# A change to a kernel

A Trainium2 kernel in raw Bass. Each change is traced through the code before it is run; then its result is given, and at the end why.

## The inputs

From the reference program:

~~~python
kernel_name = 'mk_xattn_seq_d2_seqx_r8_7bf2e2'
~~~

The reference program's inputs, by name, type and shape:

~~~text
x: float32 [4, 512, 160]
ctx_768: float32 [4, 77, 96]
L0_xattn_Wq: float32 [160, 160]
L0_xattn_Wk: float32 [96, 160]
L0_xattn_Wv: float32 [96, 160]
L0_xattn_Wq_ca: float32 [4, 160]
L0_xattn_Wk_ca: float32 [96, 160]
L0_xattn_Wv_ca: float32 [96, 160]
L0_xattn_Wout: float32 [160, 160]
L0_xattn_b_out: float32 [160]
L1_xattn_g1: float32 [160]
L1_xattn_be1: float32 [160]
L1_xattn_wq1: float32 [160, 1280]
L1_xattn_wk1: float32 [160, 1280]
L1_xattn_wv1: float32 [160, 1280]
L1_xattn_wo1: float32 [1280, 160]
L1_xattn_bo1: float32 [160]
L1_xattn_g2: float32 [160]
L1_xattn_be2: float32 [160]
L1_xattn_wq2: float32 [160, 1280]
L1_xattn_wk2: float32 [96, 1280]
L1_xattn_wv2: float32 [96, 1280]
L1_xattn_wo2: float32 [1280, 160]
L1_xattn_bo2: float32 [160]
L1_xattn_g3: float32 [160]
L1_xattn_be3: float32 [160]
L1_xattn_w_ff1: float32 [160, 1280]
L1_xattn_b_ff1: float32 [1280]
L1_xattn_w_ff2: float32 [640, 160]
L1_xattn_b_ff2: float32 [160]
~~~

## The kernel

This version passes the check below. Parts that the changes do not touch are left out, as marked.

~~~python
from contextlib import ExitStack
import numpy as np
import concourse.bass as bass
from concourse import mybir
F32 = mybir.dt.float32
F32R = mybir.dt.float32r
ALU = mybir.AluOpType
ACT = mybir.ActivationFunctionType
AX_X = mybir.AxisListType.X
B, S, D = 4, 512, 160
P = 128
QT = S // P
DT = D - P
SK, CTX = 77, 96
NCA = 4
SE = SK - NCA
H0, HD0, HP = 8, 20, 32
G = H0 * HP // P
HG = H0 // G
H1, HD = 20, 64
INNER = H1 * HD
# ... lines 22 to 29 left out
        self.sem = ctx.enter_context(nc.semaphore(name))
        self.per, self.credit, self.step = per, credit, step
    def at(self, b, k):
        return (b * self.per + (k + 1) + self.credit) * self.step
# ... lines 34 to 40 left out
        sb = lambda n, s, d=F32: ctx.enter_context(nc.sbuf_tensor(name + n, s, d))
# ... lines 42 to 44 left out
        self.hi, self.lo, self.tail = sb("y_hi", [P, S], F32R), sb("y_lo", [P, S], F32R), sb("y_tail", [3 * DT, S], F32R)
# ... lines 46 to 63 left out
class Norm:
    def __init__(self, store, i, gain, shift):
        self.before, self.gain, self.shift = i * B, gain, shift
        self.x, self.hat, self.full, self.full_tail = store.x, store.hat, store.full, store.full_tail
        self.hi, self.lo, self.tail, self.stats = store.hi, store.lo, store.tail, store.stats
# ... lines 69 to 93 left out
    def deviations(self, pool, b):
        pool.wait_ge(self.s_moments.sem, self.s_moments.at(self.before + b, QT - 1))
        pool.tensor_tensor(self.veps[:], self.moments[:, :, 1], self.eps[:], ALU.add).then_inc(self.s_veps.sem, 1)
        pool.wait_ge(self.s_veps.sem, self.s_veps.at(self.before + b, 0))
        pool.tensor_tensor(self.rstd[:], self.veps[:], self.half[:], ALU.pow).then_inc(self.s_rstd.sem, 1)
    def standardize(self, dve, b):
        dve.wait_ge(self.s_rstd.sem, self.s_rstd.at(self.before + b, 0))
        dve.wait_ge(self.s_turned.sem, self.s_turned.at(self.before + b, -1))
        for q in range(QT):
            dve.tensor_scalar(self.hat[:, q, :], self.x[:, bass.ds(b * QT + q, 1), :].rearrange("p a d -> p (a d)"),
                              self.moments[:, q, 0:1], self.rstd[:, q:q + 1], ALU.subtract, ALU.mult).then_inc(self.s_hat.sem, 1)
# ... lines 105 to 129 left out
    def round(self, act, b, operands_free):
        operands_free(act)
        hi, _, tail = self.operands(b)
        act.wait_ge(self.s_full.sem, self.s_full.at(self.before + b, 0))
        act.copy(hi[:], self.full[:]).then_inc(self.s_hi.sem, 1)
        act.wait_ge(self.s_full.sem, self.s_full.at(self.before + b, 1))
        act.copy(tail[0:DT, :], self.full_tail[:]).then_inc(self.s_hi.sem, 1)
        act.copy(tail[2 * DT:3 * DT, :], self.full_tail[:]).then_inc(self.s_hi.sem, 1)
# ... lines 138 to 140 left out
    def remainder(self, dve, b, operands_free):
        operands_free(dve)
        hi, lo, tail = self.operands(b)
        dve.wait_ge(self.s_hi.sem, self.s_hi.at(self.before + b, 0))
        dve.tensor_tensor(lo[:], self.full[:], hi[:].bitcast(F32), ALU.subtract).then_inc(self.s_lo.sem, 1)
        dve.wait_ge(self.s_hi.sem, self.s_hi.at(self.before + b, 1))
        dve.tensor_tensor(tail[DT:2 * DT, :], self.full_tail[:], tail[0:DT, :].bitcast(F32), ALU.subtract).then_inc(self.s_lo.sem, 1)
# ... lines 148 to 156 left out
    def project_tokens(self, pe, bank, w, c0, q, n=P):
# ... lines 158 to 161 left out
        return pe.matmul(bank, self.tail[:, t], w.tail[:, c], start=False, stop=True)
class Overlaid:
    def __init__(self, main, tail):
        self.main, self.tail = main, tail
class Split:
    LOADS, ROUNDED, REST = 4, 2, 2
    def __init__(self, ctx, nc, name):
        sb = lambda n, s: ctx.enter_context(nc.sbuf_tensor(name + n, s, F32R))
        self.hi, self.lo, self.tail = sb("hi", [P, INNER]), sb("lo", [P, INNER]), sb("tail", [3 * DT, INNER])
    @staticmethod
    def load(sp, w, raw, loaded):
        sp.dma_start(raw.main[:, :], w[0:P, :]).then_inc(loaded, 16)
        for r in range(3):
            sp.dma_start(raw.tail[r * DT:(r + 1) * DT, :], w[P:D, :]).then_inc(loaded, 16)
# ... lines 176 to 185 stand in the diff
    LEAD = 2
    V_BUF = (0, 1, 2, 0, 1)
# ... lines 188 to 192 left out
    def over(step, b, j, n, more, *rest):
        if j < n:
            step(b, j, *rest)
        elif more:
            step(b + 1, j - n, *rest)
    with ExitStack() as ctx:
        sb = lambda n, s, d=F32: ctx.enter_context(nc.sbuf_tensor("sa_" + n, s, d))
# ... lines 200 to 209 left out
        b_scores, b_turn, b_out, b_proj = [banks.pair(0), banks.pair(2)], banks[4:6], banks[6], banks[7]
# ... lines 211 to 229 left out
        s_o = sig("out_projected", 2, 2)
        s_bias = sig("bias_added", 1)
        s_x = sig("x_updated", 2, 2)
        def following(b, more):
            return (ln, b + 1, b + 1) if more else (next_ln, b + 1, 0)
        def wait_turned_copied(eng, b, u, e):
            s = s_evac_act if e == 1 else s_evac
            eng.wait_ge(s.sem, s.at(b, u))
        @block.tensor
        def _(pe):
# ... lines 240 to 260 left out
            def scores(b, u):
# ... lines 262 to 267 left out
                for i, (a, c) in enumerate(((0, 0), (1, 0), (0, 1))):
                    for e in range(2):
                        rows = slice(e * HD, (e + 1) * HD)
# ... lines 271 to 273 left out
            def turns(b, u):
# ... lines 275 to 277 left out
                for e in range(2):
                    if u == 0:
                        pe.wait_ge(s_x.sem, s_x.at(b, e - 2))
# ... lines 281 to 296 left out
            def project_out(q, first, end):
                for j in range(first, end):
                    last = pe.matmul(b_turn[q // 2][:, q % 2 * D:(q % 2 + 1) * D], att[:, j, q * P:(q + 1) * P],
                                     w_o[:, j, :], start=(j == 0), stop=(j == NPAIR - 1))
                return last
# ... lines 302 to 317 left out
            def batch(b, more):
                for d in range(ND):
# ... lines 320 to 325 left out
                    if d == TURN_MAIN:
                        norm.turn_main(pe, nb, ident, b_proj, lambda: pe.wait_ge(s_klo.sem, s_klo.at(b, d // 2 + 2)))
                    if d == TURN_TAIL:
                        norm.turn_tail(pe, nb, ident, b_proj, lambda: pe.wait_ge(s_klo.sem, s_klo.at(b, d // 2 + 2)))
# ... lines 330 to 346 left out
                for q in range(1, QT):
                    last = project_out(q, 0, NPAIR)
                    if q % 2 == 1:
                        last.then_inc(s_o.sem, 1)
            over_batches(pe, batch)
        @block.scalar
        def _(act):
            for s in (s_exp, s_att, s_evac_act):
                act.sem_inc(s.sem, s.credit)
            def operands_free(b):
                def wait(eng):
                    eng.wait_ge(s_k.sem, s_k.at(b, -1))
# ... lines 359 to 363 left out
            def round_k(b, j, bank=b_proj):
                act.wait_ge(s_k.sem, s_k.at(b, j))
                act.copy(k_parts[:, j % 2, 0, :], bank).then_inc(s_khi.sem, 1)
# ... lines 367 to 374 left out
            def copy_att(b, j):
                act.wait_ge(s_pv.sem, s_pv.at(b, QT * j + QT - 1))
                act.wait_ge(s_o.sem, s_o.at(b, -1))
                act.copy(att[:, j, :], b_out).then_inc(s_att.sem, 1)
            def copy_turned(b, u):
                act.wait_ge(s_turn.sem, s_turn.at(b, 2 * u + 1))
                act.wait_ge(s_pv.sem, s_pv.at(b, u - 2))
                act.copy(turned[:, u % 2, 1, :], b_turn[1]).then_inc(s_evac_act.sem, 1)
# ... lines 383 to 413 left out
        def _(dve):
            for s in (s_qlo, s_klo, s_vsb, s_evac, s_x):
                dve.sem_inc(s.sem, s.credit)
            def operands_free(b):
                def wait(eng):
                    eng.wait_ge(s_k.sem, s_k.at(b, -1))
                return wait
            def rest_q(b, j, bank=b_proj):
                dve.wait_ge(s_qhi.sem, s_qhi.at(b, j))
                dve.scalar_tensor_tensor(out=q_parts[:, j % 2, 1, :], in0=bank, scalar=SCALE1, in1=q_parts[:, j % 2, 0, :].bitcast(F32),
                                         op0=ALU.mult, op1=ALU.subtract).then_inc(s_qlo.sem, 1)
            def rest_k(b, j, bank=b_proj):
                dve.wait_ge(s_khi.sem, s_khi.at(b, j))
                dve.tensor_tensor(k_parts[:, j % 2, 1, :], bank, k_parts[:, j % 2, 0, :].bitcast(F32), ALU.subtract).then_inc(s_klo.sem, 1)
# ... lines 428 to 441 left out
            def update(b):
                for half in range(2):
                    dve.wait_ge(s_o.sem, s_o.at(b, half))
                    if half == 0:
                        dve.wait_ge(s_bias.sem, s_bias.at(b, 0))
                    xt = x[:, bass.ds(b * QT + 2 * half, 2), :].rearrange("p a d -> p (a d)")
                    dve.tensor_tensor(xt, b_turn[half][:, 0:2 * D], xt, ALU.add).then_inc(s_x.sem, 1)
# ... lines 449 to 488 left out
        def _(pool):
# ... lines 490 to 496 left out
            def add_bias(b):
                pool.wait_ge(ln.s_hat.sem, ln.s_hat.at(ln.before + b, QT - 1))
                xt = x[:, bass.ds(b * QT, QT), :]
                pool.tensor_tensor(xt, xt, bias_o[:].unsqueeze(1).broadcast_to([P, QT, D]), ALU.add).then_inc(s_bias.sem, 1)
# ... lines 501 to 503 left out
            def batch(b, more):
                for d in range(ND):
# ... lines 506 to 510 left out
                        norm.deviations(pool, nb)
                    if more and d == LN_AT + 2:
# ... lines 513 to 523 stand in the diff
        self.s_dve = ctx.enter_context(nc.semaphore("ad_turn_bank_copied_dve"))
    @staticmethod
# ... lines 526 to 546 stand in the diff
        return item[0] in ("x", "probs") and item[2] == 1
    def bank(self, banks, item):
# ... lines 549 to 553 left out
    def wait_made(self, eng, item):
        eng.wait_ge(self.s_made, self.items.index(item) + 1)
    def copied(self, item):
        return self.s_dve if Turns.by_vector(item) else self.s_act
    def wait_copied(self, eng, item):
        same = [i for i in self.items if Turns.by_vector(i) == Turns.by_vector(item)]
        eng.wait_ge(self.copied(item), same.index(item) + 1)
def adapter(nc, t, x, ident, ctx_t, banks, splits, raws, later, last, next_ln):
    w = lambda n: t["L0_xattn_" + n]
    with ExitStack() as ctx:
        sb = lambda n, s, d=F32: ctx.enter_context(nc.sbuf_tensor("ad_" + n, s, d))
        sig = lambda n, per=1, credit=0, step=1: Signal(ctx, nc, "ad_" + n, per, credit, step)
# ... lines 566 to 573 stand in the diff
        wk, wv, wk_ca, wv_ca = (sb(n, [CTX, H0, HP]) for n in ("wk", "wv", "wk_ca", "wv_ca"))
        wq_ca = sb("wq_ca", [NCA, H0, HP])
        b_o = sb("b_out", [P, D])
        expand = sb("expand", [CTX, S])
# ... lines 578 to 584 stand in the diff
        k_all = sb("k_all", [P, G, B * SK])
        k_diag = sb("k_diag", [P, 2, G, HG, SE])
        k2_diag = sb("k2_diag", [P, B, G, HG, NCA])
        v_all = sb("v_all", [SE, B, HC])
        v2_t = sb("v2_t", [P, G, B, H0, NCA])
        v2_out = sb("v2_out", [P, D])
        probs = sb("probs", [P, 2, G, HG, SE])
        turned = sb("turned", [SE, 2, G, HG * P])
        probs1 = sb("probs1", [CTX, 4, S])
        turned1 = sb("turned1", [P, HG, QT, CTX])
        hs1 = sb("hs1", [P, G, CTX])
# ... lines 596 to 602 stand in the diff
        columns = lambda c: slice(c * (INNER // B), (c + 1) * (INNER // B))
        chunks = {3 + n: divmod(n, B) for n in range(B * len(splits))}
        flat = lambda tile: tile.rearrange("p a b -> p (a b)")
        ring = Turns(ctx, nc, NU, DELTA)
# ... lines 607 to 612 stand in the diff
        s_zero_pad = ctx.enter_context(nc.semaphore("ad_pad_cleared"))
        s_rounded = sig("weights_rounded", 2)
        s_rest = sig("weights_rest", 2)
# ... lines 616 to 633 left out
        s_pv1 = sig("products1_made", G)
# ... lines 635 to 652 left out
        s_heads = sig("heads_copied")
        s_o = sig("out_projected")
        s_x = sig("x_updated")
# ... lines 656 to 658 left out
        def _(sp):
            rows = t["ctx_768"]
# ... lines 661 to 663 left out
            sp.dma_start(ident[:], t["ident"]).then_inc(s_ident, 16)
            sp.dma_start(context[:], rows.rearrange("b k c -> k b c")).then_inc(s_ctx, 16)
            sp.dma_start(tokens[:], rows[:, SE:SK, :].rearrange("b k c -> k b c")).then_inc(s_ctx, 16)
# ... lines 667 to 669 left out
            for tile, name in ((wq_ca, "Wq_ca"), (wk, "Wk"), (wk_ca, "Wk_ca"), (wv_ca, "Wv_ca"), (wv, "Wv")):
                sp.dma_start(tile[:, :, 0:HD0], by_head(w(name))).then_inc(s_w, 16)
            sp.wait_ge(s_zero, 7)
            for h in range(H0):
                sp.dma_start(wq[to(h), h // HG, :, 0:HD0], by_head(w("Wq")[h * HD0:(h + 1) * HD0, :])).then_inc(s_wq, 16)
            sp.dma_start(x[:, QT:, :], tiles[:, QT:, :]).then_inc(s_xrest, 16)
            for h in range(H0):
                sp.dma_start(wo[to(h), h // HG, :], w("Wout")[h * HD0:(h + 1) * HD0, :]).then_inc(s_wo, 16)
            sp.dma_start(b_o[:], w("b_out").unsqueeze(0).broadcast_to([P, D])).then_inc(s_wo, 16)
# ... lines 679 to 683 left out
            sp.wait_ge(s_rest.sem, s_rest.at(len(chunks) - 1, 1))
# ... lines 685 to 689 left out
        def _(pe):
            next_ln.start_tensor(pe)
            def turn_x(b, g):
                item = ("x", b, g)
                pe.wait_ge(s_pad.sem, s_pad.at(b, 0))
# ... lines 695 to 701 stand in the diff
                pe.wait_ge(s_wq, 16 * H0)
                for k in range(G):
                    ring.wait_copied(pe, ("x", b, k))
                ring.wait_free(pe, item)
                for k in range(G):
                    last = pe.matmul(ring.bank(banks, item), flat(wq[:, k, g * HG:(g + 1) * HG, :]), x_t[:, b % 2, k, :],
                                     start=(k == 0), stop=(k == G - 1))
                last.then_inc(ring.s_made, 1)
            def scores1(s):
                b, p = divmod(s, NP)
                if p == 0:
                    for g in range(G):
                        ring.wait_copied(pe, ("x", b, g))
                if s == 0:
                    pe.wait_ge(s_q1.sem, s_q1.at(0, 0))
                    pe.wait_ge(s_v2t.sem, s_v2t.at(0, G - 1))
                else:
                    pe.wait_ge(s_exp1.sem, s_exp1.at(s - 1, 1))
                for e in range(2):
                    g, j = divmod(2 * p + e, HG)
                    rows = slice(j * HP, (j + 1) * HP)
                    last = pe.matmul(banks[e][0:CTX, :], q1[rows, g, b, :], x_t[rows, b % 2, g, :], start=True, stop=True)
                last.then_inc(s_s1.sem, 1)
            def turn_probs1(s, e):
# ... lines 726 to 728 left out
                for k in range(QT):
                    last = pe.transpose(ring.bank(banks, item)[:, k * CTX:(k + 1) * CTX],
                                        probs1[:, (2 * s + e) % 4, k * P:(k + 1) * P], ident[0:CTX, 0:CTX])
                last.then_inc(ring.s_made, 1)
            def products1(b, g):
                ring.wait_copied(pe, ("probs1", b * NP + 2 * g + 1, 1))
                if b == 0 and g == 0:
                    pe.wait_ge(s_v.sem, s_v.at(0, 1))
                if b > 0 and g == 0:
# ... lines 738 to 744 stand in the diff
                pe.wait_ge(s_hs1.sem, s_hs1.at(b, 0))
                for g in range(G):
                    for k in range(G):
                        last = pe.matmul(b_token[:, g * CTX:(g + 1) * CTX], flat(wq[:, k, g * HG:(g + 1) * HG, :]), hs1[:, k, :],
                                         start=(k == 0), stop=(k == G - 1))
                last.then_inc(s_q2p.sem, 1)
            def scores2(b):
                pe.wait_ge(s_q2.sem, s_q2.at(b, 0))
                pe.wait_ge(s_k2.sem, s_k2.at(0, b))
                for g in range(G):
                    last = pe.matmul(b_token[0:CTX, g * HG * NCA:(g + 1) * HG * NCA], q2[:, g, :],
                                     k2_diag[:, b, g, :, :].rearrange("p h k -> p (h k)"), start=True, stop=True)
                last.then_inc(s_s2.sem, 1)
            def expand_probs2(b):
# ... lines 759 to 762 left out
                pe.matmul(ring.bank(banks, item)[b * HT:(b + 1) * HT, :], flat(probs2[:]), expand[:], start=True, stop=True).then_inc(ring.s_made, 1)
# ... lines 764 to 771 left out
            def scores(u):
                b, q = divmod(u, QT)
                if q == 0:
                    for g in range(G):
                        ring.wait_copied(pe, ("queries", b, g))
# ... lines 777 to 779 left out
                for g in range(G):
                    last = pe.matmul(b_small[:, g, 0:HG * SE], q_t[:, b % 2, g, q * P:(q + 1) * P],
                                     k_diag[:, b % 2, g, :, :].rearrange("p h k -> p (h k)"), start=True, stop=True)
                last.then_inc(s_s.sem, 1)
            def turn_probs(u, g):
# ... lines 785 to 787 left out
                for j in range(HG):
                    last = pe.transpose(ring.bank(banks, item)[0:SE, j * P:(j + 1) * P], probs[:, u % 2, g, j, :], ident[:])
                last.then_inc(ring.s_made, 1)
            def products(u):
# ... lines 792 to 799 stand in the diff
                        last = pe.matmul(b_out[j * HP:(j + 1) * HP, g * P:(g + 1) * P], v_all[:, b, h * HP:(h + 1) * HP],
                                         turned[:, u % 2, g, j * P:(j + 1) * P], start=True, stop=True)
                last.then_inc(s_pv.sem, 1)
# ... lines 803 to 814 stand in the diff
                last = pe.transpose(b_token[0:CTX, b * SK:(b + 1) * SK], context[:, b, :], ident[0:SK, 0:SK])
            last.then_inc(s_cturn.sem, 1)
            for g in range(G):
                turn_x(0, g)
            pe.wait_ge(s_w, 16 * N_W)
            for g in range(G):
                last = pe.matmul(b_small[:, g, 0:B * CTX], flat(wq_ca[:, g * HG:(g + 1) * HG, :]), flat(tokens[:]), start=True, stop=True)
            last.then_inc(s_q1p.sem, 1)
            pe.wait_ge(s_ct.sem, s_ct.at(0, 0))
            for g in range(G):
                cols = slice(g * HG, (g + 1) * HG)
                own_tokens = ctx_t[:, :, SE:SK]
                pe.matmul(b_s1[:, g, 0:NK], flat(wk[:, cols, :]), ctx_t[:, :, 0:SE], start=True, stop=True)
# ... lines 828 to 833 stand in the diff
                if b % 2 == 1:
                    last.then_inc(s_vp.sem, 1)
# ... lines 836 to 850 stand in the diff
                    turn_probs(u - 1, 0)
# ... lines 852 to 878 stand in the diff
            def copy_turned1(s, e):
# ... lines 880 to 882 left out
                if p % 2 == 0 and e == 0 and s > 0:
                    act.wait_ge(s_pv1.sem, s_pv1.at(b, p // 2 - 1))
                act.copy(turned1[:, (2 * p + e) % HG, :, :].rearrange("p k c -> p (k c)"), ring.bank(banks, item)[:, 0:QT * CTX]).then_inc(ring.s_act, 1)
            def exp1(s, e):
                if e == 0:
                    act.wait_ge(s_max1.sem, s_max1.at(s, 0))
                if s >= 2:
                    ring.wait_made(act, ("probs1", s - 2, e))
                i = (2 * s + e) % 4
                act.activation(probs1[:, i, :], banks[e][0:CTX, :], ACT.Exp, bias=negmax1[:, i:i + 1], accum_out=total1[:, i:i + 1]).then_inc(s_exp1.sem, 1)
# ... lines 893 to 896 left out
            def copy_turned(u):
# ... lines 898 to 900 left out
                    act.wait_ge(s_pv.sem, s_pv.at(u - 2, 0))
# ... lines 902 to 910 stand in the diff
                if b >= 2:
                    act.wait_ge(s_s.sem, s_s.at((b - 2) * QT + QT - 1, 0))
                act.activation(q_t[:, b % 2, g, :], ring.bank(banks, item), ACT.Copy, scale=SCALE0).then_inc(ring.s_act, 1)
            def copy_x(b):
                item = ("x", b, 0)
                ring.wait_made(act, item)
                if b >= 2:
                    act.wait_ge(s_s1.sem, s_s1.at((b - 2) * NP + NP - 1, 0))
                    ring.wait_made(act, ("queries", b - 2, 1))
                act.copy(x_t[:, b % 2, 0, :], ring.bank(banks, item)).then_inc(ring.s_act, 1)
            def copy_hs1(b):
                act.wait_ge(s_pv1.sem, s_pv1.at(b, 1))
                if b > 0:
                    act.wait_ge(s_q2p.sem, s_q2p.at(b - 1, 0))
                act.copy(flat(hs1[:]), b_token[:, 0:G * CTX]).then_inc(s_hs1.sem, 1)
            def copy_q2(b):
# ... lines 927 to 929 left out
                act.activation(flat(q2[:]), b_token[:, 0:G * CTX], ACT.Copy, scale=SCALE0).then_inc(s_q2.sem, 1)
            def exp2(b):
                act.wait_ge(s_sub2.sem, s_sub2.at(b, 0))
                act.activation(flat(probs2[:]), flat(probs2[:]), ACT.Exp).then_inc(s_exp2.sem, 1)
            def copy_expanded(b):
                item = ("expanded", b, 0)
                rows = slice(b * HT, (b + 1) * HT)
                ring.wait_made(act, item)
                act.copy(probs2x[rows, :], ring.bank(banks, item)[rows, :]).then_inc(ring.s_act, 1)
            act.wait_ge(s_cturn.sem, s_cturn.at(0, 0))
            act.copy(ctx_t[:].rearrange("p b k -> p (b k)"), b_token[0:CTX, 0:B * SK]).then_inc(s_ct.sem, 1)
# ... lines 941 to 946 stand in the diff
            for s in range(SLOTS):
                b, k = divmod(s, QT)
                u = s - DELTA
# ... lines 950 to 953 left out
                if 1 <= s <= NU:
                    copy_turned1(s - 1, 0)
# ... lines 956 to 962 stand in the diff
                    copy_q2(b - 1)
# ... lines 964 to 967 left out
                if s in chunks:
# ... lines 969 to 986 stand in the diff
        @block.vector
        def _(dve):
            next_ln.start_vector(dve)
            dve.memset(x_pad[:], 0.0).then_inc(s_zero_pad, 1)
# ... lines 991 to 999 stand in the diff
                ring.wait_made(dve, item)
                if b >= 2:
                    dve.wait_ge(s_s1.sem, s_s1.at((b - 2) * NP + NP - 1, 0))
                    ring.wait_made(dve, ("queries", b - 2, 1))
                dve.tensor_copy(x_t[:, b % 2, 1, :], ring.bank(banks, item)).then_inc(ring.s_dve, 1)
            def max1(s):
                i = s % 2 * 2
                dve.wait_ge(s_s1.sem, s_s1.at(s, 0))
                dve.tensor_reduce(negmax1[:, i:i + 2], b_s1[0:CTX, :, :], AX_X, ALU.max, negate=True).then_inc(s_max1.sem, 1)
# ... lines 1009 to 1012 left out
            def shift(u):
# ... lines 1014 to 1020 left out
                dve.tensor_tensor(probs[:, u % 2, :, :, :], s4, m.unsqueeze(3).broadcast_to([P, G, HG, SE]), ALU.subtract).then_inc(s_sub.sem, 1)
            def inverses(u):
                dve.wait_ge(s_exp.sem, s_exp.at(u, 0))
                dve.tensor_reduce(total[:, u % 2, :], probs[:, u % 2, :, :, :].rearrange("p g h k -> p (g h) k"), AX_X, ALU.add).then_inc(s_sum.sem, 1)
# ... lines 1025 to 1031 left out
                dve.tensor_copy(turned[:, u % 2, 1, :], ring.bank(banks, item)[0:SE, :]).then_inc(ring.s_dve, 1)
            def update(u):
# ... lines 1034 to 1040 stand in the diff
                dve.wait_ge(s_s2.sem, s_s2.at(b, 0))
                dve.tensor_reduce(top2[:], s3, AX_X, ALU.max).then_inc(s_top2.sem, 1)
# ... lines 1043 to 1045 left out
                dve.tensor_tensor(probs2[:], s3, spread(top2), ALU.subtract).then_inc(s_sub2.sem, 1)
            def finish2(b):
                dve.wait_ge(s_exp2.sem, s_exp2.at(b, 0))
                dve.tensor_reduce(total2[:], probs2[:], AX_X, ALU.add).then_inc(s_sum2.sem, 1)
# ... lines 1050 to 1053 left out
            pad_x(0)
            copy_x(0)
            dve.wait_ge(s_kp.sem, s_kp.at(0, 0))
            dve.tensor_copy(k_all[:], b_s1[:, :, 0:B * SK]).then_inc(s_ka.sem, 1)
            dve.wait_ge(s_w, 16 * N_W)
            for g in range(G):
# ... lines 1060 to 1080 stand in the diff
                    inverses1(s)
                if 0 <= u - 1 < NU:
# ... lines 1083 to 1094 stand in the diff
                if s == NU - 1:
# ... lines 1096 to 1101 stand in the diff
            for tile in (wq_ca, wk, wk_ca, wv, wv_ca, wq, wo):
                pool.memset(tile[:], 0.0).then_inc(s_zero, 1)
            each = lambda ap: ap.unsqueeze(2)
            mask = own[:, 0, 0:HG]
            def spread_keys(b):
                if b >= 2:
                    pool.wait_ge(s_s.sem, s_s.at((b - 2) * QT + QT - 1, 0))
                pool.tensor_tensor(k_diag[:, b % 2, :, :, :], each(k_all[:, :, b * SE:(b + 1) * SE]).broadcast_to([P, G, HG, SE]),
                                   mask.unsqueeze(1).unsqueeze(3).broadcast_to([P, G, HG, SE]), ALU.mult).then_inc(s_kd.sem, 1)
            def add_bias(b):
                xb = x[:, b * QT:(b + 1) * QT, :]
                pool.wait_ge(s_pad.sem, s_pad.at(b, 0))
                pool.tensor_tensor(xb, xb, b_o[:].unsqueeze(1).broadcast_to([P, QT, D]), ALU.add).then_inc(s_bias.sem, 1)
# ... lines 1115 to 1117 left out
            for b in range(B):
                c = B * SE + b * NCA
                pool.tensor_tensor(k2_diag[:, b, :, :, :], each(k_all[:, :, c:c + NCA]).broadcast_to([P, G, HG, NCA]),
                                   mask.unsqueeze(1).unsqueeze(3).broadcast_to([P, G, HG, NCA]), ALU.mult).then_inc(s_k2.sem, 1)
            for s in range(SLOTS):
                b, k = divmod(s, QT)
                u = s - DELTA
# ... lines 1125 to 1128 left out
                        pool.tensor_scalar(probs1[:, i, :], probs1[:, i, :], inverse1[:, i:i + 1], 1.0, ALU.mult, ALU.mult).then_inc(s_norm1.sem, 1)
                if 0 <= u < NU:
# ... lines 1131 to 1138 stand in the diff
                    add_bias(b)
                if s == NU - 2:
                    next_ln.deviations(pool, 0)
class Folded:
# ... lines 1143 to 1148 left out
    def __init__(self, ctx, nc):
        sb = lambda n, s, d: ctx.enter_context(nc.sbuf_tensor("fold_" + n, s, d))
        self.hi, self.lo = (sb(n, [P, B, self.CHUNKS, self.EVEN], F32R) for n in ("hi", "lo"))
        self.tail = sb("tail", [3 * DT, B, self.CHUNKS, self.EVEN], F32R)
        self.values = sb("values", [self.WIDTH, B, self.TILES, D], F32)
    def rows(self, i):
        return min(self.WIDTH, H1 * SK - self.STARTS[i])
    def pair(self, tile, j):
        at = lambda h: h // self.CH * self.EVEN + h % self.CH * SK
        first, step = at(2 * j), at(2 * j + 1) - at(2 * j)
        both = tile.rearrange("p b c k -> p b (c k)")[:, :, first:first + 2 * step]
# ... lines 1160 to 1167 left out
def crossattn(nc, block, x, x_ready, ident, ctx_t, ln, next_ln, wq_t, w_k, w_v, w_o, folded, bias_o, banks, next_w, next_parts, later):
# ... lines 1169 to 1180 left out
    with ExitStack() as ctx:
        sb = lambda n, s, d=F32: ctx.enter_context(nc.sbuf_tensor("ca_" + n, s, d))
# ... lines 1183 to 1192 left out
        raw = Overlaid(wq_t[:].rearrange("p j d -> p (j d)")[:, 0:INNER], w_k[:])
        b_main, b_tail, b_u, b_k, b_v = banks.pair(0), banks.pair(2), banks.pair(4), banks[6], banks[7]
        b_scores, b_turn, b_out = [banks.pair(0), banks.pair(2)], banks[4:6], banks[6:8]
# ... lines 1196 to 1222 left out
        s_x = sig("x_updated", 1, 2)
        s_raw, s_later = (ctx.enter_context(nc.semaphore(f"ca_{n}_loaded")) for n in ("raw", "later"))
        s_rounded = sig("next_rounded", Split.ROUNDED)
        s_rest = sig("next_rest", Split.REST)
        columns = lambda b: slice(b * (INNER // B), (b + 1) * (INNER // B))
# ... lines 1228 to 1238 left out
        def wait_turn_bank(pe, t, what):
# ... lines 1240 to 1243 left out
            else:
                t0, before = turns_of[n]
                if before in ("main", "tail"):
                    norm, nb = following(t0 // QT)
                    pe.wait_ge(norm.s_full.sem, norm.s_full.at(norm.before + nb, 0 if before == "main" else 1))
                else:
                    pe.wait_ge(s_evac.sem, s_evac.at(t0, before))
        def operands_free(b):
            def wait(eng):
                if b >= 2:
                    eng.wait_ge(s_scores.sem, s_scores.at(QT * (b - 2) + QT - 1, 1))
# ... lines 1255 to 1269 left out
        def _(pe):
# ... lines 1271 to 1278 left out
            def main(j):
# ... lines 1280 to 1284 left out
            def tail(j):
# ... lines 1286 to 1328 left out
            def products(t, g):
# ... lines 1330 to 1332 left out
                if g == 0:
                    pe.wait_ge(s_x.sem, s_x.at(t - 2, 0))
# ... lines 1335 to 1381 left out
        two = B // 2
# ... lines 1383 to 1446 left out
        def _(dve):
# ... lines 1448 to 1450 left out
            low = slice(2 * DT, 3 * DT)
# ... lines 1452 to 1471 left out
            def update(t):
                dve.wait_ge(s_pv.sem, s_pv.at(t, NG - 1))
                if t % QT == 0:
                    dve.wait_ge(s_bias.sem, s_bias.at(t // QT, 0))
                dve.tensor_tensor(x[:, t, :], b_out[t % 2][:, 0:D], x[:, t, :], ALU.add).then_inc(s_x.sem, 1)
# ... lines 1477 to 1556 left out
def feedfwd(nc, block, cross, x, ident, ln, w_1, b_1, w_2, bias_o, banks, out):
    with ExitStack() as ctx:
        sb = lambda n, s, d=F32: ctx.enter_context(nc.sbuf_tensor("ff_" + n, s, d))
# ... lines 1560 to 1562 left out
        b_gate, b_a, b_out, b_ln = banks[0:2], banks[2:4], banks[4:6], banks[6:8]
# ... lines 1564 to 1567 left out
        s_o = sig("out_projected", 2, 1)
        s_bias = sig("bias_added", 1)
        s_x = sig("x_updated", QT, QT)
# ... lines 1571 to 1675 left out
def build(nc, t, out):
    w = lambda n: t["L1_xattn_" + n]
    with ExitStack() as ctx:
        psum = ctx.enter_context(nc.psum_tensor("banks", [P, 8, 512], F32))
        banks = Banks(psum)
        keep = lambda n, s, d=F32: ctx.enter_context(nc.sbuf_tensor(n, s, d))
        x = keep("x", [P, B * QT, D])
        ident = keep("ident", [P, P])
# ... lines 1684 to 1695 left out
        with ExitStack() as early:
            wa, wc = (Split(early, nc, f"w{c}_") for c in "ac")
            w_o1 = early.enter_context(nc.sbuf_tensor("w_o1", [P, NPAIR, D], F32))
# ... lines 1699 to 1703 left out
            tail = early.enter_context(nc.sbuf_tensor("raw_tail", [3 * DT, INNER], F32))
            raws = [Overlaid(main[:].rearrange("p j d -> p (j d)")[:, 0:INNER], rest[:]) for main, rest in ((wq_t, w_k2), (w_o2, w_v2), (w_o1, tail))]
# ... lines 1706 to 1729 left out
~~~

## The check

Each version is built for the chip and then run in the instruction-level simulator with its race detector on. The run must end, and the outputs must be finite and agree with the reference within bounds. A version can fail by a data race, a semaphore race, a deadlock, NaN or inf, wrong values, a read of memory that it has not written, or a refusal by the build. The simulator fills memory that was never written with NaN and refuses most reads of bytes that still belong to an earlier tile. The race detector takes semaphore waits and drains, with what follows from them, as order. Queue order serves between TensorE's matmuls and transposes, except in the row-tile case below; on another engine it does not order a compute instruction's write after an earlier compute instruction's read, whatever the distance. It also counts as data races, when nothing orders them, two engines on one PSUM bank and 32-partition quadrant, reads included; two matmuls from different row tiles of one tiling mode into one bank and quadrant; and two Pool instructions in which different Q7 cores both read or both write the same 16 partitions, the cores being counted from each operand's start partition. A wait on an engine's compute instruction covers its earlier compute instructions. Most reads of SBUF or PSUM bytes last written under another tensor's name are refused, padding included.

## Change 1, to the kernel above

~~~diff
--- before.py
+++ after.py
@@ -176,10 +176,12 @@
     def round(self, act, raw, c, rounded):
         act.copy(self.hi[:, c], raw.main[:, c]).then_inc(rounded, 1)
         act.copy(self.tail[:, c], raw.tail[:, c]).then_inc(rounded, 1)
-    def rest(self, dve, raw, c, made):
+    def rest(self, eng, raw, c, made, first=0):
         low = slice(2 * DT, 3 * DT)
-        dve.tensor_tensor(self.lo[:, c], raw.main[:, c], self.hi[:, c].bitcast(F32), ALU.subtract).then_inc(made, 1)
-        dve.tensor_tensor(self.tail[low, c], raw.tail[low, c], self.tail[low, c].bitcast(F32), ALU.subtract).then_inc(made, 1)
+        eng.tensor_tensor(self.lo[:, c], raw.main[:, c], self.hi[:, c].bitcast(F32), ALU.subtract).then_inc(made, 1)
+        if first:
+            eng.wait_ge(made, first)
+        eng.tensor_tensor(self.tail[low, c], raw.tail[low, c], self.tail[low, c].bitcast(F32), ALU.subtract).then_inc(made, 1)
 def selfattn(nc, block, x, ident, ln, next_ln, w_q, w_k, w_v, w_o, bias_o, banks):
     NU = NPAIR * QT
     ND = NU // 2
@@ -513,11 +515,12 @@
                         add_bias(b + 1)
             over_batches(pool, batch)
         return lambda eng: eng.wait_ge(s_x.sem, s_x.at(B - 1, 1))
+OUT_LAG = 7
 class Turns:
     BANKS = (2, 3)
     def __init__(self, ctx, nc, units, delta):
         self.items = []
-        for s in range(units + delta + 3):
+        for s in range(units + OUT_LAG):
             self.items += Turns.of_slot(s, units, delta)
         self.s_made = ctx.enter_context(nc.semaphore("ad_turn_bank_filled"))
         self.s_act = ctx.enter_context(nc.semaphore("ad_turn_bank_copied_act"))
@@ -526,21 +529,19 @@
     def of_slot(s, units, delta):
         b, k = divmod(s, QT)
         u = s - delta
-        out = [("x", 0, g) for g in range(G)] if s == 0 else []
+        out = [("x", 0, g) for g in range(G)] + [("queries", 0, g) for g in range(G)] if s == 0 else []
         out += [("probs1", s - 1, e) for e in range(2)] if 1 <= s <= units else []
         out += [("probs", u - 1, g) for g in range(G)] if 1 <= u <= units else []
-        if k == 0 and b < B:
-            out += [("queries", b, 0)]
+        if k == 0 and b + 1 < B:
+            out += [("x", b + 1, g) for g in range(G)]
         if k == 1 and b + 1 < B:
-            out += [("x", b + 1, 0)]
+            out += [("queries", b + 1, 0)]
         if k == 2 and 1 <= b <= B:
             out += [("expanded", b - 1, 0)]
         if k == 2 and b == 0:
             out += [("token_outputs", 0, 0)]
-        if k == 2 and b + 1 < B:
-            out += [("x", b + 1, 1)]
-        if k == 3 and b < B:
-            out += [("queries", b, 1)]
+        if k == 3 and b + 1 < B:
+            out += [("queries", b + 1, 1)]
         return out
     @staticmethod
     def by_vector(item):
@@ -566,8 +567,9 @@
         HC = H0 * HP
         NP = H0 // 2
         NU = B * QT
-        DELTA = 4
+        DELTA = 1
         SLOTS = NU + DELTA + 3
+        HR = 5
         HT = H0 * NCA
         wq = sb("wq", [P, G, H0, HP])
         wo = sb("wo", [P, G, D])
@@ -578,7 +580,7 @@
         own = sb("own", [P, G, H0])
         context = sb("context", [SK, B, CTX])
         tokens = sb("tokens", [NCA, B, CTX])
-        x_pad = sb("x_pad", [P, 2, QT, H0, HP])
+        x_pad = sb("x_pad", [P, 3, QT, H0, HP])
         x_t = sb("x_t", [P, 2, G, S])
         q_t = sb("q_t", [P, 2, G, S])
         q1 = sb("q1", [P, G, B, CTX])
@@ -596,7 +598,7 @@
         q2 = sb("q2", [P, G, CTX])
         probs2 = sb("probs2", [CTX, H0, NCA])
         probs2x = sb("probs2x", [P, S])
-        heads = sb("heads", [P, 2, G, P])
+        heads = sb("heads", [P, HR, G, P])
         negmax1, total1, inverse1 = (sb(n, [CTX, 4]) for n in ("negmax1", "total1", "inverse1"))
         top, total, inverse = (sb(n, [P, 2, H0]) for n in ("top", "total", "inverse"))
         top2, total2, inverse2 = (sb(n, [CTX, H0]) for n in ("top2", "total2", "inverse2"))
@@ -607,6 +609,8 @@
         NK = B * SE
         b_s1, b_small, b_token, b_out = banks.pair(0), banks.pair(5), banks[7], banks[4]
         OUT = G * P
+        out_banks = {NU - 3: banks[5], NU - 2: banks[6]}
+        out_of = lambda u: out_banks.get(u, b_out)[:, OUT:OUT + D]
         s_ident, s_in, s_xrest, s_w, s_wq, s_wo, s_raw, s_later, s_last, s_ctx = (ctx.enter_context(nc.semaphore(f"ad_{n}_loaded")) for n in
             ("ident", "first_x", "other_x", "weights", "wq", "out_weights", "raw", "later", "last", "context"))
         s_zero = ctx.enter_context(nc.semaphore("ad_cleared"))
@@ -695,7 +699,7 @@
                 ring.wait_free(pe, item)
                 for q in range(QT):
                     last = pe.transpose(ring.bank(banks, item)[:, q * P:(q + 1) * P],
-                                        x_pad[:, b % 2, q, g * HG:(g + 1) * HG, :].rearrange("p h c -> p (h c)"), ident[:])
+                                        x_pad[:, b % 3, q, g * HG:(g + 1) * HG, :].rearrange("p h c -> p (h c)"), ident[:])
                 last.then_inc(ring.s_made, 1)
             def project_queries(b, g):
                 item = ("queries", b, g)
@@ -738,7 +742,7 @@
                     pe.wait_ge(s_sub2.sem, s_sub2.at(b - 1, 0))
                 for k in range(QT):
                     for j in range(HG):
-                        last = pe.matmul(b_token[j * HP:(j + 1) * HP, g * CTX:(g + 1) * CTX], x_pad[:, b % 2, k, HG * g + j, :],
+                        last = pe.matmul(b_token[j * HP:(j + 1) * HP, g * CTX:(g + 1) * CTX], x_pad[:, b % 3, k, HG * g + j, :],
                                          turned1[:, j, k, :], start=(k == 0), stop=(k == QT - 1))
                 last.then_inc(s_pv1.sem, 1)
             def project_hs1(b):
@@ -792,8 +796,8 @@
                 b = u // QT
                 for g in range(G):
                     ring.wait_copied(pe, ("probs", u, g))
-                if u > 0:
-                    pe.wait_ge(s_x.sem, s_x.at(u - 1, 0))
+                if u >= OUT_LAG - DELTA - 2:
+                    pe.wait_ge(s_x.sem, s_x.at(u - (OUT_LAG - DELTA - 2), 0))
                 for g in range(G):
                     for j in range(HG):
                         h = g * HG + j
@@ -803,12 +807,14 @@
             def project_out(u):
                 b, q = divmod(u, QT)
                 rows = slice(b * HT, (b + 1) * HT)
-                pe.wait_ge(s_heads.sem, s_heads.at(u, 0))
+                pe.wait_ge(s_heads.sem, s_heads.at(min(u + 3, NU - 1), 0))
+                if u == NU - 1:
+                    pe.wait_ge(s_x.sem, s_x.at(NU - QT, 0))
                 if q == 0:
                     ring.wait_copied(pe, ("expanded", b, 0))
                 for g in range(G):
-                    pe.matmul(b_out[:, OUT:OUT + D], heads[:, u % 2, g, :], wo[:, g, :], start=(g == 0), stop=False)
-                pe.matmul(b_out[:, OUT:OUT + D], probs2x[rows, q * P:(q + 1) * P], v2_out[rows, :], start=False, stop=True).then_inc(s_o.sem, 1)
+                    pe.matmul(out_of(u), heads[:, u % HR, g, :], wo[:, g, :], start=(g == 0), stop=False)
+                pe.matmul(out_of(u), probs2x[rows, q * P:(q + 1) * P], v2_out[rows, :], start=False, stop=True).then_inc(s_o.sem, 1)
             pe.wait_ge(s_ident, 16)
             pe.wait_ge(s_ctx, 32)
             for b in range(B):
@@ -828,6 +834,9 @@
                 pe.matmul(b_s1[:, g, NK:NK + B * NCA], flat(wk_ca[:, cols, :]), own_tokens, start=True, stop=True)
                 last = pe.matmul(b_s1[:, g, NK + B * NCA:NK + 2 * B * NCA], flat(wv_ca[:, cols, :]), own_tokens, start=True, stop=True)
             last.then_inc(s_kp.sem, 1)
+            scores1(0)
+            for g in range(G):
+                project_queries(0, g)
             for b in range(B):
                 bank = (b_out, b_token)[b // 2]
                 last = pe.matmul(bank[0:SE, b % 2 * HC:(b % 2 + 1) * HC], ctx_t[:, b, 0:SE], flat(wv[:]), start=True, stop=True)
@@ -836,15 +845,17 @@
             for s in range(SLOTS):
                 b, k = divmod(s, QT)
                 u = s - DELTA
-                if s < NU:
+                if 1 <= s < NU:
                     scores1(s)
+                if k == 3 and b < B:
+                    products1(b, 0)
                 if 1 <= s <= NU:
                     turn_probs1(s - 1, 0)
                     turn_probs1(s - 1, 1)
                 if k == 1 and 1 <= b <= B:
                     project_hs1(b - 1)
-                if 0 <= u - 3 < NU:
-                    project_out(u - 3)
+                if 0 <= s - OUT_LAG < NU - 3:
+                    project_out(s - OUT_LAG)
                 if 0 <= u < NU:
                     scores(u)
                 if 0 <= u - 1 < NU:
@@ -852,27 +863,26 @@
                     turn_probs(u - 1, 1)
                 if 0 <= u - 2 < NU:
                     products(u - 2)
-                if k == 0 and b < B:
-                    project_queries(b, 0)
+                if k == 0 and b + 1 < B:
+                    turn_x(b + 1, 0)
+                    turn_x(b + 1, 1)
                 if k == 0 and 1 <= b <= B:
                     products1(b - 1, 1)
-                if k == 1 and b + 1 < B:
-                    turn_x(b + 1, 0)
                 if k == 1 and 1 <= b <= B:
                     scores2(b - 1)
+                if k == 1 and b + 1 < B:
+                    project_queries(b + 1, 0)
                 if k == 2 and 1 <= b <= B:
                     expand_probs2(b - 1)
                 if s == 2:
                     token_outputs()
-                if k == 2 and b + 1 < B:
-                    turn_x(b + 1, 1)
-                if k == 2 and b < B:
-                    products1(b, 0)
-                if k == 3 and b < B:
-                    project_queries(b, 1)
+                if k == 3 and b + 1 < B:
+                    project_queries(b + 1, 1)
                 if s == NU + 1:
                     pe.wait_ge(s_exp1.sem, s_exp1.at(NU - 1, 1))
                     next_ln.turn(pe, 0, ident, banks[0:2], lambda i: None)
+            for u in range(NU - 3, NU):
+                project_out(u)
         @block.scalar
         def _(act):
             next_ln.start_scalar(act)
@@ -902,9 +912,9 @@
                 act.copy(turned[:, u % 2, 0, :], ring.bank(banks, item)[0:SE, :]).then_inc(ring.s_act, 1)
             def copy_heads(u):
                 act.wait_ge(s_pv.sem, s_pv.at(u, 0))
-                if u >= 2:
-                    act.wait_ge(s_o.sem, s_o.at(u - 2, 0))
-                act.copy(flat(heads[:, u % 2, :, :]), b_out[:, 0:G * P]).then_inc(s_heads.sem, 1)
+                if u >= HR:
+                    act.wait_ge(s_o.sem, s_o.at(u - HR, 0))
+                act.copy(flat(heads[:, u % HR, :, :]), b_out[:, 0:G * P]).then_inc(s_heads.sem, 1)
             def copy_queries(b, g):
                 item = ("queries", b, g)
                 ring.wait_made(act, item)
@@ -941,6 +951,10 @@
             copy_x(0)
             act.wait_ge(s_q1p.sem, s_q1p.at(0, 0))
             act.activation(q1[:].rearrange("p g b c -> p g (b c)"), b_small[:, :, 0:B * CTX], ACT.Copy, scale=SCALE0).then_inc(s_q1.sem, 1)
+            exp1(0, 0)
+            exp1(0, 1)
+            for g in range(G):
+                copy_queries(0, g)
             for i, bank in enumerate((b_out, b_token)):
                 act.wait_ge(s_vp.sem, s_vp.at(0, i))
                 act.copy(flat(v_all[:, 2 * i:2 * i + 2, :]), bank[0:SE, 0:2 * HC]).then_inc(s_v.sem, 1)
@@ -956,7 +970,7 @@
                     copy_turned1(s - 1, 1)
                 if k == 2 and 1 <= b <= B:
                     exp2(b - 1)
-                if s < NU:
+                if 1 <= s < NU:
                     exp1(s, 0)
                     exp1(s, 1)
                 if k == 1 and 1 <= b <= B:
@@ -969,18 +983,18 @@
                     i, c = chunks[s]
                     act.wait_ge(s_raw, 16 * Split.LOADS * len(splits))
                     splits[i][1].round(act, raws[i], columns(c), s_rounded.sem)
-                if k == 0 and b < B:
-                    copy_queries(b, 0)
+                if k == 0 and b + 1 < B:
+                    copy_x(b + 1)
                 if k == 1 and b + 1 < B:
-                    copy_x(b + 1)
+                    copy_queries(b + 1, 0)
                 if k == 2 and 1 <= b <= B:
                     copy_expanded(b - 1)
                 if s == 2:
                     item = ("token_outputs", 0, 0)
                     ring.wait_made(act, item)
                     act.copy(v2_out[:], ring.bank(banks, item)[:, 0:D]).then_inc(ring.s_act, 1)
-                if k == 3 and b < B:
-                    copy_queries(b, 1)
+                if k == 3 and b + 1 < B:
+                    copy_queries(b + 1, 1)
                 if s == NU + 1:
                     act.wait_ge(s_later, 16 * len(later))
                     next_ln.scale_and_round(act, 0, banks[0:2], lambda eng: None)
@@ -991,9 +1005,9 @@
             dve.wait_ge(s_zero_pad, 1)
             dve.wait_ge(s_in, 16)
             def pad_x(b):
-                if b >= 2:
-                    dve.wait_ge(s_pv1.sem, s_pv1.at(b - 2, 1))
-                dve.tensor_copy(x_pad[:, b % 2, :, :, 0:HD0].rearrange("p q h c -> p (q h) c"),
+                if b >= 3:
+                    dve.wait_ge(s_pv1.sem, s_pv1.at(b - 3, 1))
+                dve.tensor_copy(x_pad[:, b % 3, :, :, 0:HD0].rearrange("p q h c -> p (q h) c"),
                                 x[:, b * QT:(b + 1) * QT, :].rearrange("p q (h c) -> p (q h) c", h=H0)).then_inc(s_pad.sem, 1)
             def copy_x(b):
                 item = ("x", b, 1)
@@ -1034,7 +1048,7 @@
                 dve.wait_ge(s_o.sem, s_o.at(u, 0))
                 if u % QT == 0:
                     dve.wait_ge(s_bias.sem, s_bias.at(u // QT, 0))
-                dve.tensor_tensor(x[:, u, :], b_out[:, OUT:OUT + D], x[:, u, :], ALU.add).then_inc(s_x.sem, 1)
+                dve.tensor_tensor(x[:, u, :], out_of(u), x[:, u, :], ALU.add).then_inc(s_x.sem, 1)
             s3 = b_token[0:CTX, 0:HT].rearrange("p (h k) -> p h k", h=H0)
             spread = lambda tile: tile[:].unsqueeze(2).broadcast_to([CTX, H0, NCA])
             def shift2(b):
@@ -1060,21 +1074,20 @@
                 each = b_s1[:, g, B * SK:B * SK + B * NCA].rearrange("p (b t) -> p b t", b=B)
                 dve.tensor_tensor(v2_t[:, g, :, :, :], each.unsqueeze(2).broadcast_to([P, B, H0, NCA]),
                                   own[:, g, :].unsqueeze(1).unsqueeze(3).broadcast_to([P, B, H0, NCA]), ALU.mult).then_inc(s_v2t.sem, 1)
+            max1(0)
+            dve.wait_ge(s_xrest, 16)
+            pad_x(1)
             for s in range(SLOTS):
                 b, k = divmod(s, QT)
                 u = s - DELTA
                 if k == 2 and 1 <= b <= B:
                     shift2(b - 1)
-                if s == 1:
-                    dve.wait_ge(s_xrest, 16)
-                if k == 1 and b + 1 < B:
-                    pad_x(b + 1)
-                if s < NU:
+                if 1 <= s < NU:
                     max1(s)
                 if k == 2 and 1 <= b <= B:
                     finish2(b - 1)
-                if 0 <= u - 3 < NU:
-                    update(u - 3)
+                if 0 <= s - OUT_LAG < NU - 3:
+                    update(s - OUT_LAG)
                 if 0 <= u < NU:
                     shift(u)
                 if s < NU:
@@ -1083,12 +1096,10 @@
                     copy_turned(u - 1)
                 if 0 <= u < NU:
                     inverses(u)
-                if k == 2 and b + 1 < B:
+                if k == 0 and b + 1 < B:
                     copy_x(b + 1)
-                if s in chunks:
-                    i, c = chunks[s]
-                    dve.wait_ge(s_rounded.sem, s_rounded.at(s - 3, 1))
-                    splits[i][1].rest(dve, raws[i], columns(c), s_rest.sem)
+                if k == 3 and b + 2 < B:
+                    pad_x(b + 2)
                 if s == NU - 2:
                     dve.wait_ge(s_x.sem, s_x.at(QT - 1, 0))
                     next_ln.statistics(dve, 0)
@@ -1096,6 +1107,8 @@
                     next_ln.standardize(dve, 0)
                 if s == NU + 1:
                     next_ln.remainder(dve, 0, lambda eng: None)
+            for u in range(NU - 3, NU):
+                update(u)
         @block.gpsimd
         def _(pool):
             next_ln.start_gpsimd(pool)
@@ -1131,8 +1144,12 @@
                     pr = probs[:, u % 2, :, :, :].rearrange("p g h k -> p (g h) k")
                     pool.wait_ge(s_inv.sem, s_inv.at(u, 0))
                     pool.tensor_tensor(pr, pr, inverse[:, u % 2, :].unsqueeze(2).broadcast_to([P, H0, SE]), ALU.mult).then_inc(s_norm.sem, 1)
-                if k == 2 and 1 <= b < B:
-                    spread_keys(b)
+                if s in chunks:
+                    i, c = chunks[s]
+                    pool.wait_ge(s_rounded.sem, s_rounded.at(s - 3, 1))
+                    splits[i][1].rest(pool, raws[i], columns(c), s_rest.sem, s_rest.at(s - 3, 0))
+                if k == 2 and b + 1 < B:
+                    spread_keys(b + 1)
                 if s == 3:
                     pool.wait_ge(s_wo, 16 * N_WO)
                 if k == 3 and b < B:
~~~

### Trace

1. Hunks in order.
- `Split.rest` takes an engine and an optional wait on `made` between its two ops.
- `OUT_LAG = 7`; the `Turns` range becomes `units + OUT_LAG`.
- `of_slot`: queries of batch 0 join slot 0; x(b+1) at k=0; queries(b+1) at k=1 and k=3.
- `DELTA` 4 to 1, so `SLOTS` = 20; `HR = 5`; `x_pad` 3 deep; `heads` 5 deep.
- `out_of(u)`: banks[5] for u=13, banks[6] for u=14, otherwise banks[4], columns 256:416.
- PE: `products` waits `s_x.at(u-4)`; `project_out` waits heads `min(u+3,15)`; `scores1(0)` and the queries are hoisted; `products1(b,0)` moves to k=3; a tail loop runs u=13..15.
- ACT: `copy_heads` mod 5; `exp1(0,*)` and `copy_queries(0,*)` hoisted; copies moved.
- DVE: `pad_x` mod 3; `max1(0)`, `pad_x(1)` hoisted; `rest` removed; tail updates.
- Pool: `rest` added; `spread_keys(b+1)` at k=2.

2. Ring order. With G=2, the list is slot 0: x(0,*), queries(0,*), x(1,*); slot 1: probs1(0,*), queries(1,0); slot 2: probs1(1,*), probs(0,*), token_outputs; slot 3: probs1(2,*), probs(1,*), queries(1,1). PE issues these in the same order; `products1` is not a ring item. ACT copies x(0,0), queries(0,*), x(1,0), then follows the slots; the position of `copy_turned` within a slot is left out. DVE copies x(0,1), x(1,1), then probs(u,1). The counts line up.

3. Hoisted `scores1(0)` against banks 0 and 1. The matmuls before it write `b_s1[:, g, ...]`, which is `banks.pair(0)`, and increment `s_kp`. DVE reads them twice: `tensor_copy(k_all[:], b_s1[:, :, 0:B * SK])` and the `v2_t` products. Can `scores1(0)` overwrite before those reads end? At s=0 it waits `s_v2t.at(0, G - 1)`, the last `v2_t` op, and a wait on a DVE instruction covers the earlier `k_all` copy. That closes it. `exp1(0,0)` waits `s_max1.at(0,0)`; `max1(0)` waits `s_s1`, so DVE and ACT reads of the banks are sequential. `scores1(1)` waits `s_exp1.at(0,1)`.

4. Prologue cycle? ACT: copy_x(0), q1, exp1(0,*), copy_queries(0,*), v copies. PE: scores1(0) needs q1 (earlier on ACT), queries need x copies (earlier), v matmuls follow. DVE `copy_x(1)` at s=0 follows `inverses1(0)`, which needs exp1(0), already issued. `turn_x(1,*)` waits `s_pad.at(1,0)`, supplied by the hoisted `pad_x(1)`. Nothing waits in a circle.

5. Bank 4 between PE, ACT and DVE. `products(v)` runs at slot v+3 (u-2, u=s-1); `project_out(w)` and `update(w)` at slot w+7. In slot s, PE runs project_out(s-7), then products(s-3). `products(v)` waits `s_x.at(v-4)`: at s=7, products(4) waits update(0), which waits project_out(0). `project_out(w)` waits heads(w+3): at s=7, heads(3), the copy of products(3) from slot 6. So the chain is products(3), heads(3), project_out(0), update(0), products(4), heads(4), project_out(1). For v<4, products(v) has no `s_x` wait. Is products(1) at slot 4 ordered after `copy_heads(0)` reads `b_out[:, 0:G * P]`? Before the change the chain ran through `s_x.at(u-1)`, project_out(u-1) and heads(u-1). That chain is gone for v=1,2,3.

6. Any other path for products(1)? It waits `ring.wait_copied(pe, ("probs", 1, g))`; probs(1,0) is copied by ACT `copy_turned(1)`. A wait on that ACT instruction covers `copy_heads(0)` only if `copy_heads(0)` was issued earlier on ACT. products(0) runs at slot 3, so `copy_heads(0)` cannot run before PE slot 3. turn_probs(1,0) is also in PE slot 3 (u-1=1), before products(0). The call sites of `copy_heads` and `copy_turned` are in lines 950 to 953 and 964 to 967, left out. PE waits in slot 4 before products(1): `scores1(4)` waits `s_exp1.at(3,1)`, and turn_probs1(3,*), turn_probs(2,*) call `ring.wait_free`. Ring items alternate two banks; probs(2,1) needs the item two earlier freed, probs1(3,1), copied by ACT `copy_turned1(3,1)` in slot 4. If `copy_heads(u-2)` stands in ACT slot 3, the wait on the slot-4 copy covers it. If it stands as `copy_heads(u-3)` in slot 4, project_out(s-7) needing heads(s-4) in the same slot fits either placement. In the passing code project_out(u-3) waited heads(u-3) near the top of slot s, and update(u-3) then gated products(u-2); a placement in 950 to 953, ahead of `copy_turned1(s-1,0)`, is covered as well. Only a u-3 call in 964 to 967 would leave it open. The printed lines do not show a fault here.

7. First use of bank 4: products(0) at slot 3 against the ACT `v_all` copy; products(0) waits on probs(0,0), copied later on ACT. Covered. `products1(0,0)` waits `s_v.at(0,1)` for `b_token`.

8. Tail. In-loop project_out covers w=0..12 (slots 7..19); products(15) at slot 18 waits update(11), DVE slot 18. project_out(12) waits heads(15). project_out(13), (14) write banks 5, 6; the last readers there are `shift(15)` on DVE at slot 16, covered by the wait on update(11). project_out(15) waits `s_x.at(12)`, freeing bank 4. `copy_heads(15)` waits `s_o.at(10)`, slot 17. Statistics at s=14 waits update(3), slot 10. No cycle appears.

9. `x_pad` mod 3: `pad_x(2)` at s=3, `pad_x(3)` at s=7 waits `s_pv1.at(0,1)`, slot 4, which also covers turn_x(0,*). `add_bias(b)` waits `s_pad.at(b,0)`. `copy_turned1` at p=2,e=0 waits products1(b,0): item s=4b+2 is turned at slot 4b+3, after `products1(b,0)`, which needs probs1(4b+1,1) from slot 4b+2. Consistent. `copy_x(b)` and `copy_queries(b,*)` for b=2: `s_s1.at(3)` at slot 3, before slot 4; `s_s.at(3)` is scores(3) at slot 4, before slot 5. `spread_keys(2)` at s=6 waits the same count.

10. `rest` on Pool. Operands are SBUF, so the PSUM ban is not touched. With DT=32, the tail op covers partitions 64:96 and the first op 0:128. The check counts cores from each operand's start partition: the tail op uses cores 0 and 1 on partitions 64:96, which the 128-partition ops serve with cores 4 and 5. The first op is ordered before the tail op by `eng.wait_ge(made, first)`, value `s_rest.at(0,0)` = 1, then 3, and so on. What orders the tail op before the next Pool instruction? At s=3 the tail op is followed by `pool.wait_ge(s_wo, ...)` and `add_bias(0)`, a 128-partition read and write of `x`, waiting only `s_pad.at(0,0)`. At s=4 the probs1 and probs normalisations follow, waiting on DVE inverses. No printed wait on `s_rest.at(s-3,1)` stands on Pool. `s_rest` is otherwise waited only by SP, at the end. The Trainium skill, page "GPSIMD Engine Reference", states that consecutive Pool instructions are no barrier between cores. So cores 0,1 (tail op) and cores 4,5 (`add_bias(0)`) both read and write partitions 64:96 unordered. The check's rule is phrased by partitions, not bytes; the added wait between two ops on disjoint tensors points the same way. Lines 1125 to 1128 are left out, but after the tail op of s=3 they next run at s=4, after `add_bias(0)`.

11. The output is `F32R` written from Pool; whether the builder accepts it, the Trainium skill does not say.

12. Weighing. Step 10 gives an unordered Pool pair at slot 3 on every schedule, first among the findings. A build refusal of float32r on Pool is possible but not shown; step 6 rests on omitted lines. The forecast is a data race between the tail `rest` op and the following Pool instruction.

Verdict before the run: it fails with a data race (chance of passing: 22 in 100).

### Result

The version failed with a data race.

~~~text
RaceCondition: Serialization hazard (Pool instruction with Q7 core 0 reading SBUF partitions 64-79 then Pool instruction with Q7 core 4 reading SBUF partitions 64-79): the earlier instruction is Pool instruction #33 and engine Pool is only synchronized with Pool instructions through #32 when the current instruction issues; two Q7 cores both reading, or both writing, the same 16 SBUF partitions at the same time can corrupt data and hang the Pool engine (seen on trn2 hardware). Make the Pool engine wait for the earlier instruction's completion before it issues the current one.
Earlier instruction:
I-2013 :  PL TensorTensor wait:S[ad_weights_rest]>=1 out=[dt.float32r@wa_tail_set+81920:[[1280, 32], [1, 320]]] in=[dt.float32@w_k2_set+81920:[[1280, 32], [1, 320]], dt.float32@wa_tail_set+81920:[[1280, 32], [1, 320]]] op=AluOpType.subtract  update:S[ad_weights_rest]++1
Current instruction:
I-2016 :  PL TensorTensor wait:S[ad_x_padded]>=1 out=[dt.float32@x_set:[[2560, 128], [1, 640]]] in=[dt.float32@x_set:[[2560, 128], [1, 640]], dt.float32@ad_b_out_set:[[160, 128], [0, 4], [1, 160]]] op=AluOpType.add  update:S[ad_bias_added]++1
~~~

## Trying a fix

Step 10 found it: #33 is the tail `rest` on wa_tail partitions 64 to 95, core 0; #36's place is taken by I-2016, `add_bias(0)`, core 4. Pool is synchronized only through #32. Pool needs a wait on each chunk's second `s_rest` count, which serves every chunk.

~~~diff
--- before.py
+++ after.py
@@ -1149,4 +1149,5 @@
                     pool.wait_ge(s_rounded.sem, s_rounded.at(s - 3, 1))
                     splits[i][1].rest(pool, raws[i], columns(c), s_rest.sem, s_rest.at(s - 3, 0))
+                    pool.wait_ge(s_rest.sem, s_rest.at(s - 3, 1))
                 if k == 2 and b + 1 < B:
                     spread_keys(b + 1)
~~~

The counts are 2, 4, 6 and so on, each reached by the tail op just issued, so Pool cannot block itself, and every later Pool instruction follows the tail op. The same wait covers `spread_keys` and the normalisations of the next slot. The remaining risk is a fault that the stop at slot 3 hid: bank 4 between `copy_heads` and `products` for units 1 to 3 rests on left-out call sites. A pass is more likely than not. Chance of passing: 77 in 100.

The patched version passed the check.

The pass confirms that the missing wait after the tail op was the fault; the patched version was not run on a chip. The patch cures it and gives up only the overlap of the tail op with later Pool work. "#36's place is taken by I-2016" is false: the message numbers only #32 and #33. Core 0 serves 64-79, not all of "partitions 64 to 95". The forecast's bank 4 risk guessed at left-out call sites; no race showed there.

## Why change 1 failed

The rule is the check's: two Pool instructions in which different Q7 cores both read, or both write, the same 16 partitions need a wait or an explicit drain between them, whatever the tensors, with cores counted from each operand's start partition. The message reports corruption and hangs seen on trn2. The Trainium skill, "GPSIMD Engine Reference", says that consecutive Pool instructions are no barrier. Before the change `rest` ran on `dve`, outside this rule.

The trace in hindsight. Step 10 decided it and named the reported pair, the tail `rest` op and `add_bias(0)` at s=3. Steps 2 and 6 rested on left-out call sites of `copy_turned` and `copy_heads`; the patched version keeps those lines, so the bank 4 doubt raised no race in the simulator. The float32r doubt of step 11 is settled for the build: I-2013 was built with a `dt.float32r` output on Pool.

To carry over. When an op moves to Pool and its operands start at another partition than those of the Pool instructions around it, check the Pool instruction after it as well as the one before: wherever different cores of the two both read, or both write, the same 16 partitions, Pool must wait, directly or through a wait that covers it, for the earlier one's completion, or execute an explicit drain, before it issues the later one, even on unrelated tensors.
